# A change to a kernel

A Trainium2 kernel in Tile for eight cores. Each change is traced through the code before it is run; then its result is given, and at the end why.

## The inputs

From the reference program:

~~~python
kernel_name = 'mk_flamingo_gated_d1_seqx_r4_f37d0c'
~~~

The reference program's inputs, by name, type and shape, before any split over the cores:

~~~text
x: bfloat16 [32, 128, 256]
ctx_1024: bfloat16 [32, 128, 256]
g_xattn: bfloat16 [1]
g_ffn: bfloat16 [1]
L0_xattn_w_q: bfloat16 [256, 256]
L0_xattn_b_q: bfloat16 [256]
L0_xattn_w_k: bfloat16 [256, 256]
L0_xattn_b_k: bfloat16 [256]
L0_xattn_w_v: bfloat16 [256, 256]
L0_xattn_b_v: bfloat16 [256]
L0_xattn_w_o: bfloat16 [256, 256]
L0_xattn_b_o: bfloat16 [256]
L0_ffn_W1: bfloat16 [8, 256, 1024]
L0_ffn_b1: bfloat16 [8, 1024]
L0_ffn_W2: bfloat16 [8, 1024, 256]
L0_ffn_b2: bfloat16 [8, 256]
L0_ffn_Wr: bfloat16 [256, 8]
L0_ffn_br: bfloat16 [8]
~~~

## The kernel

This version passes the check below. Parts that the changes do not touch are left out, as marked.

~~~python
import concourse.bass as bass
import concourse.tile as tile
from concourse import mybir
from concourse.masks import make_identity
from concourse.libnrt import CoreAddress, get_dma_mask_from_physical, logical_to_physical_core_id
BF = mybir.dt.bfloat16
# ... lines 7 to 12 stand in the diff
NEG = -1.0e30
def input_shard_spec():
    s8 = ("core_a", "core_b", "hbm")
    return {"x": (s8, None, None), "ctx_1024": (s8, None, None)}
def gather_to_rank0(tc, cc, out, every, ob):
    nc = tc.nc
    out_v = out.rearrange("(r b) s d -> b s r d", b=4)
    for arm in tc.SwitchCoreId([mybir.EngineType.Pool, mybir.EngineType.SP]):
        r = arm.logical % 8
        first = arm.logical - r
        me = int(arm) % 128
        if r:
            to = logical_to_physical_core_id(first, arm.node_id_4)
            addr = CoreAddress.from_physical(to)
            mask = get_dma_mask_from_physical(me, to)
            for b in range(4):
                cc.remote_dma(every[:, b, r], ob[:, b], remote_sem=cc.sems[b], pid=addr.pnc,
                              routing_id=addr.rid, dma_engine_mask=mask)
        else:
            cc.wait_entry_barrier(synchronizes=[])
            inc = sum(bin(get_dma_mask_from_physical(logical_to_physical_core_id(first + p, arm.node_id_4), me)
                          ).count("1") for p in range(1, 8))
            nc.sync.dma_start(out=out_v[0, :, 0], in_=ob[:, 0])
            for b in range(4):
                cc.wait_inc(cc.sems[b], inc, acquire=[every[:, b]])
                if b:
                    nc.sync.dma_start(out=out_v[b, :, 0], in_=ob[:, b])
                nc.sync.dma_start(out=out_v[b, :, 1:8], in_=every[:, b, 1:8])
def kernel(tc, ins, outs):
    nc = tc.nc
    out = outs[0]
    with (
        tc.tile_pool(name="cst", bufs=1) as cst,
        tc.tile_pool(name="big", bufs=1) as big,
        tc.tile_pool(name="wk", bufs=2) as wk,
    ):
        fr_cm = tc.tile_pool(name="fr", bufs=1)
        fr = fr_cm.__enter__()
        ps_cm = tc.tile_pool(name="ps", bufs=1, space=bass.MemoryType.PSUM)
        ps = ps_cm.__enter__()
        ET = mybir.EngineType
        wn = {k: cst.tile([128, 2, 256], BF, name=f"w{k}n") for k in "qkvo"}
        def load_w(eng, k):
            eng.dma_start(out=wn[k][:], in_=ins[f"L0_xattn_w_{k}"].rearrange("(t p) d -> p t d", p=128))
        load_w(nc.scalar, "k")
        xt = fr.tile([128, 4, 256], BF, name="xt")
        nc.sync.dma_start(out=xt[:], in_=ins["x"].rearrange("b s d -> s b d"))
        g0 = cst.tile([128, 2], BF, name="g0")
        nc.gpsimd.dma_start(out=g0[:, 0:1], in_=ins["g_xattn"][:].unsqueeze(0).to_broadcast([128, 1]))
        nc.gpsimd.dma_start(out=g0[:, 1:2], in_=ins["g_ffn"][:].unsqueeze(0).to_broadcast([128, 1]))
        cx = fr.tile([128, 4, 256], BF, name="cx")
        nc.sync.dma_start(out=cx[:], in_=ins["ctx_1024"].rearrange("b s d -> s b d"))
        mh = cst.tile([128, 4], F32, name="mh")
        nc.vector.memset(mh[:], -0.5)
        warm = cst.tile([128, 4], F32, name="warm")
        nc.scalar.activation(warm[:], mh[:], AF.Tanh)
        load_w(nc.scalar, "q")
        load_w(nc.scalar, "v")
        bqk = cst.tile([4, 2, 4, 16], BF, name="bqk")
        for j, k in enumerate("qk"):
            nc.sync.dma_start(out=bqk[:, j], in_=ins[f"L0_xattn_b_{k}"].rearrange("(m i d) -> m i d", m=4, i=4))
        load_w(nc.sync, "o")
        bor = cst.tile([1, 256], BF, name="bor")
        nc.sync.dma_start(out=bor[:], in_=ins["L0_xattn_b_o"][:].unsqueeze(0))
        bvc = cst.tile([128, 2], BF, name="bvc")
        nc.sync.dma_start(out=bvc[:], in_=ins["L0_xattn_b_v"].rearrange("(t p) -> p t", p=128))
        boc = cst.tile([128, 2], BF, name="boc")
        nc.sync.dma_start(out=boc[:], in_=ins["L0_xattn_b_o"].rearrange("(t p) -> p t", p=128))
        brb = cst.tile([128, 8], BF, name="brb")
        nc.sync.dma_start(out=brb[:], in_=ins["L0_ffn_br"][:].unsqueeze(0).to_broadcast([128, 8]))
        wr = cst.tile([128, 2, 8], BF, name="wr")
        nc.sync.dma_start(out=wr[:], in_=ins["L0_ffn_Wr"].rearrange("(t p) e -> p t e", p=128))
        w1 = [big.tile([128, 2, 1024], BF, name=f"w1_{e}") for e in range(8)]
        w2 = [big.tile([128, 8, 256], BF, name=f"w2_{e}") for e in range(8)]
        b1n = cst.tile([64, 128], BF, name="b1n")
        b2n = cst.tile([8, 256], BF, name="b2n")
        for e in range(8):
            nc.sync.dma_start(out=w1[e][:], in_=ins["L0_ffn_W1"][e].rearrange("(t p) h -> p t h", p=128))
            nc.sync.dma_start(out=w2[e][:], in_=ins["L0_ffn_W2"][e].rearrange("(c p) d -> p c d", p=128))
# ... lines 92 to 99 stand in the diff
        wT = {}
        for k in "kq":
            wT[k] = cst.tile([128, 2, 16, 32], BF, name=f"w{k}T")
            nc.vector.memset(wT[k][:], 0.0)
        nc.vector.memset(bpad[:], 0.0)
        nc.vector.memset(bpad[:, 1, :, 16:17], 1.0)
        wT["v"] = cst.tile([128, 2, 256], BF, name="wvT")
        wT["o"] = cst.tile([128, 2, 256], BF, name="woT")
        NM = [fr.tile([128, 4, 4, 32], BF, name=f"NM{b}") for b in range(4)]
        nc.vector.memset(NM[0][:], 0.0)
        nc.vector.memset(NM[1][:], 0.0)
        ones = cst.tile([128, 128], BF, name="ones")
        crow = cst.tile([128, 256], BF, name="crow")
        row0 = cst.tile([128, 128], BF, name="row0")
        msk = big.tile([128, 5, 8], BF, name="msk")
        mk = cst.tile([128, 128], BF, name="mk")
        mk4 = mk[:].unsqueeze(1).to_broadcast([128, 4, 128])
# ... lines 117 to 131 stand in the diff
        QT = fr.tile([128, 4, 512], BF, name="QT")
        KT = fr.tile([128, 4, 512], BF, name="KT")
        qb = cst.tile([128, 2, 4], F32, name="qb")
        xn = fr.tile([128, 4, 256], BF, name="xn")
        x2 = big.tile([128, 4, 256], F32, name="x2")
        x2n = big.tile([128, 4, 256], BF, name="x2n")
        lg = big.tile([128, 4, 8], F32, name="lg")
        mx = big.tile([128, 4, 8], F32, name="mx")
        nws = cst.tile([128, 8], F32, name="nws")
        M = cst.tile([128, 2, 8], BF, name="M")
        wrg = cst.tile([128, 2, 8], BF, name="wrg")
        lgx = cst.tile([128, 4, 8], F32, name="lgx")
        pms = cst.tile([128, 5, 8], F32, name="pms")
        pws = cst.tile([128, 8], F32, name="pws")
        mv2 = cst.tile([128, 4, 2], F32, name="mv2")
        rs2 = cst.tile([128, 4], F32, name="rs2")
        nmr = cst.tile([128, 4], F32, name="nmr")
        mv1 = cst.tile([128, 4, 2], F32, name="mv1")
        rs1 = cst.tile([128, 4], F32, name="rs1")
        PTs = [fr.tile([128, 4, 4, 128], BF, name=f"PT{b}") for b in range(4)]
        def pool_constants():
            nc.gpsimd.memset(mk[:], 0.0)
            nc.gpsimd.affine_select(out=mk[:], in_=mk[:], compare_op=A.is_ge, fill=NEG, base=0,
                                    pattern=[[-1, 128]], channel_multiplier=1)
            for b in range(4):
                nc.gpsimd.memset(Va[b][:, :, 16:17], 1.0)
            nc.gpsimd.memset(ones[:], 1.0)
            nc.gpsimd.memset(crow[:], 0.0)
            nc.gpsimd.memset(row0[:], 0.0)
            nc.gpsimd.memset(row0[0:1], 1.0)
            nc.gpsimd.memset(mkT[:], 0.0)
            nc.gpsimd.affine_select(out=mkT[:], in_=mkT[:], compare_op=A.is_ge, fill=NEG, base=0,
                                    pattern=[[1, 128]], channel_multiplier=-1)
# ... lines 165 to 186 stand in the diff
            nc.vector.tensor_scalar(rs, var, 1e-5, None, A.add)
            nc.gpsimd.tensor_tensor(rs, rs, mh[:, 0:n], A.pow)
        def ln1_stats(h):
            st1 = wk.tile([128, 2, 6], F32, name="st1", tag="st1")
            j0 = 2 * h
            for j in range(2):
                nc.vector.bn_stats(st1[:, j], xt[:, j0 + j])
            for j in range(2):
                nc.vector.bn_aggr(mv1[:, j0 + j], st1[:, j])
            rstd(rs1[:, j0:j0 + 2], mv1[:, j0:j0 + 2, 1], 2)
        def ln1_apply(h):
            for j in (2 * h, 2 * h + 1):
                nc.vector.tensor_scalar(xn[:, j], xt[:, j], mv1[:, j, 0:1], rs1[:, j:j + 1], A.subtract, A.mult)
        def transpose_pair(src_ap, tag="mm"):
            pt = psum([128, 2, 2, 128], BF, "pt", tag)
            for dt in range(2):
                for j in range(2):
                    nc.tensor.transpose(pt[:, dt, j], src_ap[:, j, dt * 128:(dt + 1) * 128], ident[:])
            return pt
        def halves(dst, h):
            return dst[:, :, 256 * h:256 * h + 256].rearrange("p t (j c) -> p t j c", j=2)
        def heads_evict(k, pt):
            nc.scalar.copy(wT[k][:, :, :, 0:16], pt[:].rearrange("p t j (h d) -> p t (j h) d", d=16))
        def project(k, m, src, tag):
            p = psum([128, 512], F32, "p" + k, tag)
            for t in range(2):
                nc.tensor.matmul(p[:], wT[k][:, t, 4 * m:4 * m + 4], src[:, t], start=t == 0, stop=t == 1)
            return p
        sb, tb, pos_, pxs, st = {}, {}, {}, {}, {}
        def S(b, g):
            tok = slice(128 * b, 128 * b + 128)
            t_ = sb[b, g] = [psum([128, 4, 128], F32, "s", "s") for _ in range(2)]
            for ii in range(2):
                nc.tensor.matmul(t_[ii][:], ident[:], mk4, start=True, stop=False)
            for m in range(4):
                for ii in range(2):
                    r = slice(64 * g + 32 * ii, 64 * g + 32 * ii + 32)
                    nc.tensor.matmul(t_[ii][:, m], QT[r, m, tok], KT[r, m, tok], start=False, stop=m == 3)
        def R(b, i):
            nc.vector.tensor_reduce(NM[b][:, :, i, 16:17], sb[b, i // 2][i % 2][:], axis=AX.X, op=A.max,
                                    negate=True)
        def N(b):
            pn = sb[b, "n"] = psum([128, 4, 128], BF, "pn", "mm")
            for m in range(4):
                nc.tensor.transpose(pn[:, m], NM[b][:, m].rearrange("p i d -> p (i d)"), ident[:])
        def Q(b):
            q2 = sb[b, "q"] = wk.tile([128, 4, 128], BF, name="Q2")
            nc.vector.tensor_tensor(q2[:], sb[b, "n"][:], QT[:, :, 128 * b:128 * b + 128], A.add)
        def fill(n):
            for _ in range(n):
                pf = psum([128, 512], F32, "pf", "t")
                nc.tensor.matmul(pf[:], ident[:], mk4, start=True, stop=True)
        def T0(b, g, tag, warm=0):
            t_ = tb[b, g] = [psum([128, 4, 128], F32, "sT", tag) for _ in range(2)]
            for _ in range(warm):
                nc.tensor.matmul(t_[0][:], ident[:], mkT4, start=True, stop=True)
            for ii in range(2):
                nc.tensor.matmul(t_[ii][:], ident[:], mkT4, start=True, stop=False)
        def T(b, g, tag="t"):
            tok = slice(128 * b, 128 * b + 128)
            pre = (b, g) in tb
            t_ = tb[b, g] if pre else [psum([128, 4, 128], F32, "sT", tag) for _ in range(2)]
            tb[b, g] = t_
            for m in range(4):
                for ii in range(2):
                    r = slice(64 * g + 32 * ii, 64 * g + 32 * ii + 32)
                    nc.tensor.matmul(t_[ii][:, m], KT[r, m, tok], sb[b, "q"][r, m], start=not pre,
                                     stop=m == 3 if pre else True)
        def E(b, g):
            for ii in range(2):
                P = PTs[b][:, 2 * g + ii]
                nc.scalar.activation(P, tb[b, g][ii][:], AF.Exp)
                if (b, g) != (3, 1):
                    nc.gpsimd.affine_select(out=P, in_=P, compare_op=A.is_ge, fill=0.0, base=0,
                                            pattern=[[0, 4], [1, 128]], channel_multiplier=-1)
        def V(b):
            po = pos_[b] = psum([128, 16, 17], F32, "po", "mm")
            for i in range(4):
                for m in range(4):
                    nc.tensor.matmul(po[:, 4 * m + i], PTs[b][:, i, m], Va[b][:, 4 * m + i], start=True, stop=True)
        def O(b):
            po = pos_[b]
            ri = wk.tile([128, 16], F32, name="ri")
            nc.vector.reciprocal(ri[:], po[:, :, 16])
            o = st[b, "O"] = wk.tile([128, 16, 16], BF, name="O")
            nc.vector.tensor_tensor(o[:], po[:, :, 0:16], ri[:].unsqueeze(2).to_broadcast([128, 16, 16]), A.mult)
        def P(b, vec=False):
            o = st[b, "O"]
            pt = psum([128, 2, 128], BF, "ptO", "mm")
            for t in range(2):
                nc.tensor.transpose(pt[:, t], o[:, 8 * t:8 * t + 8].rearrange("p h d -> p (h d)"), ident[:])
            OT = st[b, "OT"] = wk.tile([128, 2, 128], BF, name="OT")
            if vec:
                nc.vector.tensor_copy(OT[:], pt[:])
            else:
                nc.scalar.copy(OT[:], pt[:])
        def X0(h):
            px = psum([128, 2, 256], F32, "px", "s")
            nc.tensor.matmul(px[:], ident[:], xt[:, 2 * h:2 * h + 2], start=True, stop=False)
            nc.tensor.matmul(px[:], row0[:], crow[:].unsqueeze(1).to_broadcast([128, 2, 256]), start=False,
                             stop=True)
            for j in range(2):
                st[2 * h + j, "px"] = px[:, j]
        def X(b):
            OT, px = st[b, "OT"], st[b, "px"]
            for t in range(2):
                nc.tensor.matmul(px, OT[:, t], wT["o"][:, t], start=False, stop=t == 1, skip_group_check=True)
            pl = st[b, "pl"] = psum([128, 8], F32, "pl", "mm")
            for t in range(2):
                nc.tensor.matmul(pl[:], OT[:, t], M[:, t], start=t == 0, stop=t == 1)
        def B(b):
            st2 = wk.tile([128, 6], F32, name="st2")
            nc.vector.bn_stats(st2[:], st[b, "px"])
            nc.vector.tensor_tensor(lgx[:, b], lgx[:, b], st[b, "pl"][:], A.add)
            nc.vector.bn_aggr(mv2[:, b], st2[:])
        def C(h):
            r = slice(2 * h, 2 * h + 2)
            rstd(rs2[:, r], mv2[:, r, 1], 2)
            for b in (2 * h, 2 * h + 1):
                nc.vector.scalar_tensor_tensor(lg[:, b], nws[:], mv2[:, b, 0:1], lgx[:, b], A.mult, A.add)
        def D(h):
            r = slice(2 * h, 2 * h + 2)
            two = (2 * h, 2 * h + 1)
            for b in two:
                nc.vector.scalar_tensor_tensor(lg[:, b], lg[:, b], rs2[:, b:b + 1], brb[:], A.mult, A.add)
            for b in two:
                nc.vector.max(mx[:, b], lg[:, b])
            nc.vector.scalar_tensor_tensor(nmr[:, r], mv2[:, r, 0], -1.0, rs2[:, r], A.mult, A.mult)
            nc.vector.tensor_tensor(msk[:, r], lg[:, r], mx[:, r, 1:2].to_broadcast([128, 2, 8]), A.is_ge)
# ... lines 316 to 322 stand in the diff
                pb_ = st["rc"] = psum([128, 512], F32, "prc", "mm")
                pm = pb_[:, 0:64].rearrange("p (a e) -> p a e", e=8)
                for t in range(2):
                    for c in range(2):
                        nc.tensor.matmul(pm[:, t], wn["o"][:, c, 128 * t:128 * t + 128], wr[:, c], start=c == 0,
                                         stop=c == 1)
                for c in range(2):
                    nc.tensor.matmul(pm[:, 2], ones[:], wr[:, c], start=c == 0, stop=c == 1)
                for b in range(4):
                    for c in range(2):
                        nc.tensor.matmul(pm[:, 3 + b], xnT[:, c, 128 * b:128 * b + 128], wr[:, c], start=c == 0,
                                         stop=c == 1)
                for t in range(2):
                    nc.tensor.matmul(pb_[0:1, 256:512], bvc[:, t:t + 1], wT["o"][:, t], start=t == 0, stop=t == 1)
                nc.scalar.mul(M[:], pm[:, 0:2], tg[:, 0:1])
                nc.scalar.copy(pms[:], pm[:, 2:7])
                return
            pb_ = st["rc"]
            pw_ = pb_[:, 64:72]
            for t in range(2):
                nc.tensor.matmul(pw_, bvc[:, t:t + 1].to_broadcast([128, 128]), M[:, t], start=t == 0, stop=False)
            for c in range(2):
                nc.tensor.matmul(pw_, boc[:, c:c + 1].to_broadcast([128, 128]), wrg[:, c], start=False,
                                 stop=c == 1)
        def router_constants3():
            pb_ = st["rc"]
            nc.vector.tensor_copy(pws[:], pb_[:, 64:72])
            nc.vector.scalar_tensor_tensor(crow[0:1], bor[:], tg[0:1, 0:1], pb_[0:1, 256:512], A.mult, A.add)
        def router_constants2():
            nc.vector.tensor_scalar(nws[:], pms[:, 0], -1.0, None, A.mult)
            sd1 = wk.tile([128, 4], F32, name="sd1")
            nc.vector.reciprocal(sd1[:], rs1[:])
            t1 = wk.tile([128, 4, 8], F32, name="t1")
            nc.vector.tensor_tensor(lgx[:], pms[:, 1:5], sd1[:].unsqueeze(2).to_broadcast([128, 4, 8]), A.mult)
            nc.vector.tensor_tensor(t1[:], nws[:].unsqueeze(1).to_broadcast([128, 4, 8]),
                                    mv1[:, :, 0:1].to_broadcast([128, 4, 8]), A.mult)
            nc.vector.tensor_tensor(t1[:], pws[:].unsqueeze(1).to_broadcast([128, 4, 8]), t1[:], A.subtract)
            nc.vector.tensor_tensor(lgx[:], lgx[:], t1[:], A.add)
        with tc.manual_schedule(engines={ET.PE, ET.Activation, ET.DVE}):
            for _ in range(6):
                pw0 = psum([128, 512], F32, "pw0", "t")
                nc.tensor.matmul(pw0[:], wT["k"][:, 0, 0:4], wT["k"][:, 0], start=True, stop=True)
            ln1_stats(0)
            ln1_stats(1)
            heads_evict("k", transpose_pair(wn["k"][:]))
            pool_constants()
            pc = [transpose_pair(cx[:, 2 * h:2 * h + 2]) for h in range(2)]
            nc.scalar.copy(halves(cxT[:], 0), pc[0][:])
            nc.vector.tensor_copy(halves(cxT[:], 1), pc[1][:])
            heads_evict("q", transpose_pair(wn["q"][:], "t"))
            nc.vector.tensor_copy(bpad[:, :, :, 0:16], bqk[:])
            pb0 = psum([128, 2, 4], BF, "pb0", "t")
            for j in range(2):
                nc.tensor.transpose(pb0[:, j], bpad[:, j].rearrange("p i d -> p (i d)"), ident[0:4, 0:4])
            ln1_apply(0)
            nc.vector.tensor_scalar(qb[:, 0], pb0[:, 0], 0.25, None, A.mult)
            nc.vector.tensor_copy(qb[:, 1], pb0[:, 1])
            ln1_apply(1)
            def k_evict(m, p, vec=False):
                if vec:
                    nc.vector.tensor_scalar(KT[:, m], p[:], qb[:, 1, m:m + 1], None, A.add)
                else:
                    nc.scalar.activation(KT[:, m], p[:], AF.Identity, bias=qb[:, 1, m:m + 1])
            def q_evict(m, p, vec):
                if vec:
                    nc.vector.tensor_scalar(QT[:, m], p[:], 0.25, qb[:, 0, m:m + 1], A.mult, A.add)
# ... lines 389 to 402 left out
            def VV(b, tag):
                pv = psum([128, 256], F32, "pv", tag)
# ... lines 405 to 407 left out
                nc.scalar.copy(Va[b][:, :, 0:16], pv[:].rearrange("p (h d) -> p h d", d=16))
            S(0, 0)
            S(0, 1)
            R(0, 0)
            R(0, 1)
            VV(0, "t")
            VV(1, "t")
            S(1, 0)
            R(0, 2)
            R(0, 3)
            nc.scalar.activation(tg[:], g0[:], AF.Tanh)
            N(0)
            pwo = transpose_pair(wn["o"][:])
            nc.scalar.mul(halves(wT["o"][:], 0), pwo[:], tg[:, 0:1])
            nc.scalar.mul(wrg[:], wr[:], tg[:, 0:1])
            S(1, 1)
            R(1, 0)
            Q(0)
            R(1, 1)
            T(0, 0)
            E(0, 0)
            router_constants(0)
            VV(2, "mm")
            S(2, 0)
            R(1, 2)
            R(1, 3)
            T(0, 1)
            E(0, 1)
            N(1)
            router_constants(1)
            S(2, 1)
            R(2, 0)
            Q(1)
            R(2, 1)
            VV(3, "mm")
            T(1, 0)
            E(1, 0)
            S(3, 0)
            R(2, 2)
            R(2, 3)
            router_constants3()
            T(1, 1)
            E(1, 1)
            N(2)
            S(3, 1)
            R(3, 0)
            Q(2)
            R(3, 1)
            V(0)
            T(2, 0)
            E(2, 0)
            T(2, 1, "s")
            E(2, 1)
            V(1)
            R(3, 2)
            O(0)
            R(3, 3)
            T0(3, 1, "s", 3)
            N(3)
            O(1)
            Q(3)
            T(3, 0)
            E(3, 0)
# ... lines 471 to 476 stand in the diff
            X(0)
            X0(1)
            X(1)
            B(0)
            V(2)
            O(2)
            B(1)
            fill(2)
            P(2)
            C(0)
            V(3)
            O(3)
            X(2)
            fill(2)
            P(3)
# ... lines 492 to 648 stand in the diff
~~~

## The check

Each version is built for the chip and then run in the instruction-level simulator with its race detector on. The run must end, and the outputs must be finite and agree with the reference within bounds. A version can fail by a data race, a semaphore race, a deadlock, NaN or inf, wrong values, a read of memory that it has not written, or a refusal by the build. The simulator fills memory that was never written with NaN and refuses most reads of bytes that still belong to an earlier tile. Tile gives a tile its slot at its first write; tiles of one tag take their slots in the order in which the code first writes them, while other ready work may be reordered; a deadlock over slots is found when the kernel is built. The race detector takes semaphore waits and drains, with what follows from them, as order. Queue order serves between TensorE's matmuls and transposes, except in the row-tile case below; on another engine it does not order a compute instruction's write after an earlier compute instruction's read, whatever the distance. It also counts as data races, when nothing orders them, two engines on one PSUM bank and 32-partition quadrant, reads included; two matmuls from different row tiles of one tiling mode into one bank and quadrant; and two Pool instructions in which different Q7 cores both read or both write the same 16 partitions, the cores being counted from each operand's start partition. A wait on an engine's compute instruction covers its earlier compute instructions. Most reads of SBUF or PSUM bytes last written under another tensor's name are refused, padding included.

## Change 1, to the kernel above

~~~diff
--- before.py
+++ after.py
@@ -7,6 +7,7 @@
 F32 = mybir.dt.float32
 F16 = mybir.dt.float16
 I32 = mybir.dt.int32
+U16 = mybir.dt.uint16
 A = mybir.AluOpType
 AF = mybir.ActivationFunctionType
 AX = mybir.AxisListType
@@ -92,8 +93,8 @@
             if e == 0:
                 nc.sync.dma_start(out=b1n[:], in_=ins["L0_ffn_b1"].rearrange("e (c p) -> (e c) p", p=128))
                 nc.sync.dma_start(out=b2n[:], in_=ins["L0_ffn_b2"][:])
-        kr = {ET.PE: {1: nc.tensor.to_reg(1)}, ET.Activation: {1: nc.scalar.to_reg(1)},
-              ET.DVE: {k: nc.vector.to_reg(k) for k in (1, 2, 512)}}
+        kr = {et: {k: eng.to_reg(k) for k in (1, 2)}
+              for eng, et in ((nc.tensor, ET.PE), (nc.scalar, ET.Activation), (nc.vector, ET.DVE))}
         ident = cst.tile([128, 128], BF, name="ident")
         make_identity(nc, ident[:])
         bpad = cst.tile([4, 2, 4, 32], BF, name="bpad")
@@ -117,15 +118,20 @@
         mkT = cst.tile([128, 128], BF, name="mkT")
         mkT4 = mkT[:].unsqueeze(1).to_broadcast([128, 4, 128])
         Va = [fr.tile([128, 16, 17], BF, name=f"Va{b}") for b in range(4)]
-        io0 = cst.tile([128, 512], F16, name="io0")
         io1 = cst.tile([128, 512], F16, name="io1")
         ut = cst.tile([128, 128], BF, name="ut")
-        pid_i = cst.tile([128, 1], F32, name="pid_i")
-        AUX = cst.tile([128, 4, 136], BF, name="AUX")
-        Ycat = big.tile([128, 2, 1536], BF, name="Ycat")
-        RB = big.tile([128, 1536], BF, name="RB")
-        xe_t = [big.tile([128, 3, 512], BF, name=f"xe{k}") for k in range(3)]
-        ye_t = [big.tile([128, 2, 512], BF, name=f"ye{k}") for k in range(2)]
+        io16 = cst.tile([128, 16], F16, name="io16")
+        io64 = cst.tile([128, 64], F16, name="io64")
+        tid = cst.tile([128, 4], F16, name="tid")
+        sel_lo = cst.tile([128, 16], F16, name="sel_lo")
+        sel_hi = cst.tile([128, 8], F16, name="sel_hi")
+        xT = big.tile([128, 1536, 2], BF, name="xT")
+        XG = big.tile([128, 1536, 2], BF, name="XG")
+        YC = big.tile([128, 3072, 2], BF, name="YC")
+        ix1 = cst.tile([128, 65], U16, name="ix1")
+        ix2 = cst.tile([128, 4, 17], U16, name="ix2")
+        xe_t = [big.tile([128, 512, 2], BF, name=f"xe{k}") for k in range(3)]
+        ye_t = [big.tile([128, 512, 2], BF, name=f"ye{k}") for k in range(2)]
         tg = cst.tile([128, 2], F32, name="tg")
         cxT = fr.tile([128, 2, 512], BF, name="cxT")
         xnT = fr.tile([128, 2, 512], BF, name="xnT")
@@ -165,22 +171,21 @@
             nc.gpsimd.memset(NM[2][:], 0.0)
             nc.gpsimd.memset(NM[3][:], 0.0)
             nc.gpsimd.memset(msk[:, 4], 0.0)
-            nc.gpsimd.iota(io0[:], pattern=[[1, 512]], base=0, channel_multiplier=0,
+            nc.gpsimd.iota(io16[:], pattern=[[1, 16]], base=0, channel_multiplier=0,
+                           allow_small_or_imprecise_dtypes=True)
+            nc.gpsimd.iota(io64[:], pattern=[[1, 64]], base=0, channel_multiplier=0,
+                           allow_small_or_imprecise_dtypes=True)
+            nc.gpsimd.iota(tid[:], pattern=[[128, 4]], base=0, channel_multiplier=1,
                            allow_small_or_imprecise_dtypes=True)
             nc.gpsimd.iota(io1[:], pattern=[[1, 512]], base=1, channel_multiplier=0,
                            allow_small_or_imprecise_dtypes=True)
             nc.gpsimd.affine_select(out=ut[:], in_=ones[:], compare_op=A.is_gt, fill=0.0, base=0,
                                     pattern=[[1, 128]], channel_multiplier=-1)
-            nc.gpsimd.iota(pid_i[:], pattern=[[0, 1]], base=0, channel_multiplier=1,
-                           allow_small_or_imprecise_dtypes=True)
-            nc.gpsimd.memset(AUX[:], 0.0)
-            nc.gpsimd.tensor_copy(AUX[:, :, 32:40], pid_i[:].unsqueeze(1).to_broadcast([128, 4, 8]))
-            for j in range(4):
-                nc.gpsimd.memset(AUX[:, j, 64:72], float(j))
-            for t_ in xe_t:
-                nc.gpsimd.memset(t_[:, 2], 0.0)
-            for t_ in ye_t:
-                nc.gpsimd.memset(t_[:], 0.0)
+            for t_ in (xT[:, 0:512], xT[:, 1024:1536], XG[:, 1026:1536], ye_t[0][:], ye_t[1][:],
+                       YC[:, 0:1024], YC[:, 2048:3072]):
+                nc.gpsimd.memset(t_, 0.0)
+            nc.gpsimd.memset(ix1[:, 64:65], 1024)
+            nc.gpsimd.memset(ix2[:, :, 16:17], 2048)
         def psum(shape, dt, nm, tag):
             return ps.tile(shape, dt, name=nm, tag=tag, bufs={"s": 4, "t": 2, "mm": 2}[tag])
         def rstd(rs, var, n):
@@ -316,7 +321,13 @@
             for b in two:
                 nc.scalar.activation(x2n[:, b], st[b, "px"], AF.Identity, bias=nmr[:, b:b + 1],
                                      scale=rs2[:, b:b + 1])
-            for b in two:
+        def TX(b):
+            pt = psum([128, 2, 128], BF, "ptX", "mm")
+            for t in range(2):
+                nc.tensor.transpose(pt[:, t], x2n[:, b, 128 * t:128 * t + 128], ident[:])
+            nc.scalar.copy(xT[:, 512 + 128 * b:640 + 128 * b].rearrange("p c t -> p t c"), pt[:])
+        def X2(h):
+            for b in (2 * h, 2 * h + 1):
                 nc.scalar.copy(x2[:, b], st[b, "px"])
         def router_constants(part):
             if part == 0:
@@ -471,6 +482,9 @@
             T(3, 1)
             E(3, 1)
             router_constants2()
+            with nc.allow_low_precision("0/1 rows"):
+                nc.vector.tensor_reduce(sel_lo[:], ident[:].rearrange("p (h l) -> p l h", l=16), axis=AX.X, op=A.add)
+                nc.vector.tensor_reduce(sel_hi[:], ident[:].rearrange("p (h l) -> p h l", l=16), axis=AX.X, op=A.add)
             P(0, True)
             P(1, True)
             X0(0)
@@ -492,157 +506,195 @@
             D(0)
             B(2)
             X(3)
-            fill(6)
             B(3)
+            TX(0)
+            TX(1)
+            X2(0)
+            pp = psum([128, 5, 8], F32, "pp", "mm")
+            nc.tensor.matmul(pp[:], ones[:], msk[:, 4:5].to_broadcast([128, 5, 8]), start=True, stop=False)
+            def count(i):
+                nc.tensor.matmul(pp[:, i + 1:5], ones[:], msk[:, i:i + 1].to_broadcast([128, 4 - i, 8]),
+                                 start=False, stop=False, skip_group_check=True)
+            count(0)
+            count(1)
+            pb1 = psum([128, 80], BF, "pb1", "mm")
+            nc.tensor.transpose(pb1[:, 0:64], b1n[:], ident[0:64, 0:64])
+            for t in range(2):
+                nc.tensor.transpose(pb1[:, 64 + 8 * t:72 + 8 * t], b2n[:, 128 * t:128 * t + 128], ident[0:8, 0:8])
+            b1T = cst.tile([128, 80], F32, name="b1T")
+            nc.scalar.copy(b1T[:], pb1[:])
             C(1)
+            fill(4)
             D(1)
-        pp = ps.tile([128, 5, 8], F32, name="pp", tag="t", bufs=2)
-        nc.tensor.matmul(pp[:], ones[:], msk[:, 4:5].to_broadcast([128, 5, 8]), start=True, stop=False)
-        for i in range(4):
-            nc.tensor.matmul(pp[:, i + 1:5], ones[:], msk[:, i:i + 1].to_broadcast([128, 4 - i, 8]),
-                             start=False, stop=False, skip_group_check=True)
-        nc.tensor.matmul(pp[:], ut[:], msk[:], start=False, stop=True)
-        ci = big.tile([1, 2, 8], I32, name="ci")
-        nc.vector.tensor_scalar(ci[:, 0], pp[0:1, 4], 1.0, None, A.max)
-        pos1 = big.tile([128, 4, 8], F32, name="pos1")
-        nc.vector.scalar_tensor_tensor(pos1[:], pp[:, 0:4], 1.0, msk[:, 0:4], A.add, A.mult)
-        G0 = wk.tile([128, 4, 512], BF, name="G", tag="G", bufs=2)
-        for j in range(4):
-            nc.vector.tensor_scalar(G0[:, j], io1[:], pos1[:, j, 0:1], None, A.is_equal)
-        cb = big.tile([1, 2, 8], F32, name="cb")
-        nc.vector.tensor_copy(cb[:, 0], pp[0:1, 4])
-        cum = big.tile([1, 8], F32, name="cum")
-        nc.vector.tensor_tensor_scan(cum[:], ones[0:1, 0:8], cb[:, 0], 0.0, A.mult, A.add)
-        nc.vector.tensor_tensor(cb[:, 1], cum[:], cb[:, 0], A.subtract)
-        nc.vector.tensor_scalar(ci[:, 1], cb[:, 1], 1024.0, None, A.min)
-        why = "counts and bases come from 0/1 masks over 512 tokens"
-        _, cnts = nc.values_load_multi_w_load_instructions(
-            ci[:, 0], engines=[ET.PE, ET.Activation, ET.DVE], min_val=1, max_val=512,
-            skip_runtime_bounds_check_because=why)
-        _, bases = nc.values_load_multi_w_load_instructions(
-            ci[:, 1], engines=[ET.DVE], min_val=0, max_val=1024, skip_runtime_bounds_check_because=why)
-        ew = big.tile([128, 4, 8], F32, name="ew")
-        nc.vector.tensor_tensor(ew[:], lg[:], mx[:, :, 0:1].to_broadcast([128, 4, 8]), A.subtract)
-        nc.scalar.activation(ew[:], ew[:], AF.Exp)
-        nc.vector.tensor_tensor(ew[:], ew[:], msk[:, 0:4], A.mult)
-        sm = big.tile([128, 4], F32, name="sm")
-        nc.vector.tensor_reduce(sm[:], ew[:], axis=AX.X, op=A.add)
-        nc.vector.reciprocal(sm[:], sm[:])
-        nc.vector.tensor_scalar(sm[:], sm[:], tg[:, 1:2], None, A.mult)
-        nc.vector.tensor_tensor(AUX[:, :, 0:8], ew[:], sm[:].unsqueeze(2).to_broadcast([128, 4, 8]), A.mult)
-        pb1 = ps.tile([128, 64], BF, name="pb1", tag="mm", bufs=2)
-        nc.tensor.transpose(pb1[:], b1n[:], ident[0:64, 0:64])
-        b1T = cst.tile([128, 64], F32, name="b1T")
-        nc.scalar.copy(b1T[:], pb1[:])
+            count(2)
+            count(3)
+            nc.tensor.matmul(pp[:], ut[:], msk[:], start=False, stop=True)
+            ew = big.tile([128, 4, 8], F32, name="ew")
+            nc.vector.tensor_tensor(ew[:], lg[:], mx[:, :, 0:1].to_broadcast([128, 4, 8]), A.subtract)
+            nc.scalar.activation(ew[:], ew[:], AF.Exp)
+            TX(2)
+            TX(3)
+            ci = big.tile([1, 2, 8], I32, name="ci")
+            nc.vector.tensor_scalar(ci[:, 0], pp[0:1, 4], 1.0, None, A.max)
+            pos1 = big.tile([128, 4, 8], F32, name="pos1")
+            nc.vector.scalar_tensor_tensor(pos1[:], pp[:, 0:4], 1.0, msk[:, 0:4], A.add, A.mult)
+            G0 = wk.tile([128, 4, 512], BF, name="G", tag="G", bufs=2)
+            for j in range(4):
+                nc.vector.tensor_scalar(G0[:, j], io1[:], pos1[:, j, 0:1], None, A.is_equal)
+            cum = big.tile([128, 8], F32, name="cum")
+            nc.vector.tensor_tensor_scan(cum[:], ones[:, 0:8], pp[:, 4], 0.0, A.mult, A.add)
+            base = big.tile([128, 8], F32, name="base")
+            nc.vector.tensor_tensor(base[:], cum[:], pp[:, 4], A.subtract)
+            nc.vector.tensor_scalar(ci[:, 1], base[0:1], 1024.0, None, A.min)
+            why = "counts and bases come from 0/1 masks over 512 tokens"
+            _, cnts = nc.values_load_multi_w_load_instructions(
+                ci[:, 0], engines=[ET.PE, ET.Activation, ET.DVE], min_val=1, max_val=512,
+                skip_runtime_bounds_check_because=why)
+            _, bases = nc.values_load_multi_w_load_instructions(
+                ci[:, 1], engines=[ET.DVE], min_val=0, max_val=1024, skip_runtime_bounds_check_because=why)
+            abs1 = big.tile([128, 4, 8], F32, name="abs1")
+            top = big.tile([128, 4, 8], F32, name="top")
+            sl = big.tile([128, 3, 8], I32, name="sl")
+            oh_lo = big.tile([128, 8, 16], F16, name="oh_lo")
+            oh_hi = big.tile([128, 8, 64], F16, name="oh_hi")
+            sh = big.tile([128, 8, 8], F16, name="sh")
+            def token_slots():
+                bm = wk.tile([128, 4, 8], F32, name="bm")
+                nc.vector.tensor_tensor(bm[:], msk[:, 0:4], base[:].unsqueeze(1).to_broadcast([128, 4, 8]), A.mult)
+                nc.vector.tensor_tensor(abs1[:], pos1[:], bm[:], A.add)
+                for j in range(4):
+                    nc.vector.max(top[:, j], abs1[:, j])
+            def slot_digits():
+                nc.vector.tensor_scalar(sl[:, 0].rearrange("p (j a) -> p j a", a=2), top[:, :, 0:2], 1.0, None,
+                                        A.subtract)
+                nc.vector.tensor_scalar(sl[:, 1], sl[:, 0], 15, None, A.bitwise_and)
+                nc.vector.tensor_scalar(sl[:, 2], sl[:, 0], 4, None, A.arith_shift_right)
+                nc.vector.tensor_tensor(oh_lo[:], sl[:, 1].unsqueeze(2).to_broadcast([128, 8, 16]),
+                                        io16[:].unsqueeze(1).to_broadcast([128, 8, 16]), A.is_equal)
+                nc.vector.tensor_tensor(oh_hi[:], sl[:, 2].unsqueeze(2).to_broadcast([128, 8, 64]),
+                                        io64[:].unsqueeze(1).to_broadcast([128, 8, 64]), A.is_equal)
+                lo4 = oh_lo[:].rearrange("p (j a) l -> p j (a l)", a=2)
+                nc.vector.tensor_tensor(lo4, lo4, tid[:].unsqueeze(2).to_broadcast([128, 4, 32]), A.mult)
         ps_cm.__exit__(None, None, None)
         fr_cm.__exit__(None, None, None)
         bk_cm = tc.tile_pool(name="bk", bufs=1, reuse_waits="tile")
         bk = bk_cm.__enter__()
         ps2_cm = tc.tile_pool(name="ps2", bufs=1, space=bass.MemoryType.PSUM, reuse_waits="tile")
         ps = ps2_cm.__enter__()
-        shp = {}
+        shp, hTs, pys, phs = {}, {}, {}, {}
+        wgt = big.tile([128, 4, 2], F32, name="wgt")
         def set_shapes(e):
-            pr, ar, vr = nc.tensor.shape_register(e), nc.scalar.shape_register(e), nc.vector.shape_register(e)
-            v2 = nc.vector.shape_register(8 + e)
-            one = (kr[ET.DVE][1], kr[ET.DVE][1])
-            n1, s5 = (kr[ET.DVE][1], cnts[e]), kr[ET.DVE][512]
-            nc.vector.move_shape([vr, v2], [[n1, one, one, one], [n1, (s5, kr[ET.DVE][2]), one, one]])
-            for eng, reg, et in ((nc.tensor, pr, ET.PE), (nc.scalar, ar, ET.Activation)):
-                k1 = kr[et][1]
-                eng.move_shape([reg], [[(k1, cnts[e]), (k1, k1), (k1, k1), (k1, k1)]])
-            shp[e] = (pr, ar, vr, v2)
-        hTs = {}
-        def gather(e):
-            set_shapes(e)
-            pr, ar, vr, v2 = shp[e]
+            shp[e] = {}
+            for eng, et in ((nc.tensor, ET.PE), (nc.scalar, ET.Activation), (nc.vector, ET.DVE)):
+                n, k1, k2 = cnts[e], kr[et][1], kr[et][2]
+                one = (k1, k1)
+                regs = shp[e][et] = [eng.shape_register(2 * e), eng.shape_register(2 * e + 1)]
+                eng.move_shape(regs, [[(k1, n), one, one, one], [(k2, n), one, one, one]])
+        def onehot(e):
+            vr = shp[e][ET.DVE][0]
             G = wk.tile([128, 4, 512], BF, name="G", tag="G", bufs=2) if e else G0
             for j in range(4 if e else 0):
                 nc.vector.tensor_scalar(G[:, j].shape_from_register(vr), io1[:].shape_from_register(vr),
                                         pos1[:, j, e:e + 1], None, A.is_equal)
-            pg = ps.tile([128, 3, 512], F32, name="pg", tag="pg", bufs=1)
-            for k in range(3):
-                for j in range(4):
-                    lhs = x2n[:, j, 128 * k:128 * k + 128] if k < 2 else AUX[:, j, e:e + 128]
-                    nc.tensor.matmul(pg[:, k].shape_from_register(pr), lhs, G[:, j].shape_from_register(pr),
-                                     start=j == 0, stop=j == 3)
-            xe = xe_t[e % 3]
-            nc.vector.tensor_copy(xe[:, 0:2].shape_from_register(v2), pg[:, 0:2].shape_from_register(v2))
-            nc.vector.tensor_copy(xe[:, 2].shape_from_register(vr), pg[:, 2].shape_from_register(vr))
-            nc.vector.tensor_copy(RB[:, bass.ds(bases[e], 512)], xe[:, 2])
-        pys = {}
+            return G
+        def gather(e, G):
+            pr, (vr, v2) = shp[e][ET.PE][0], shp[e][ET.DVE]
+            pg = ps.tile([128, 2, 512], F32, name="pg", tag="py", bufs=2)
+            for j in range(4):
+                for k in range(2):
+                    nc.tensor.matmul(pg[:, k].shape_from_register(pr), x2n[:, j, 128 * k:128 * k + 128],
+                                     G[:, j].shape_from_register(pr), start=j == 0, stop=j == 3)
+            for k in range(2):
+                nc.vector.tensor_copy(xe_t[e % 3][:, :, k].shape_from_register(v2), pg[:, k].shape_from_register(vr))
+        def take(e):
+            nc.vector.tensor_copy(xe_t[e % 3][:], XG[:, bass.ds(bases[e], 512)])
         def ffn1_chunk(e, c):
-            pr, ar, vr, v2 = shp[e]
-            xe = xe_t[e % 3]
+            (pr, pr2), ar = shp[e][ET.PE], shp[e][ET.Activation][0]
             if c == 0:
                 hTs[e] = wk.tile([128, 8, 512], BF, name="hT", tag="hT", bufs=2)
-            ph = ps.tile([128, 512], F32, name="ph", tag="ph", bufs=3)
+            ph = ps.tile([128, 512], F32, name="ph", tag="ph", bufs=4)
             for t in range(2):
                 nc.tensor.matmul(ph[:].shape_from_register(pr), w1[e][:, t, 128 * c:128 * c + 128],
-                                 xe[:, t].shape_from_register(pr), start=t == 0, stop=t == 1)
+                                 xe_t[e % 3][:, :, t].shape_from_register(pr2), start=t == 0, stop=t == 1)
             nc.scalar.activation(hTs[e][:, c].shape_from_register(ar), ph[:].shape_from_register(ar),
                                  AF.Gelu, bias=b1T[:, 8 * e + c:8 * e + c + 1])
         def ffn2_chunk(e, c):
-            pr, ar, vr, v2 = shp[e]
+            pr, (vr, v2) = shp[e][ET.PE][0], shp[e][ET.DVE]
             if c == 0:
-                pys[e] = ps.tile([128, 2, 512], F32, name="py", tag="py", bufs=1)
+                pys[e] = ps.tile([128, 2, 512], F32, name="py", tag="py", bufs=2)
             for t in range(2):
                 nc.tensor.matmul(pys[e][:, t].shape_from_register(pr), w2[e][:, c, 128 * t:128 * t + 128],
                                  hTs[e][:, c].shape_from_register(pr), start=c == 0, stop=c == 7)
             if c == 7:
                 ye = ye_t[e % 2]
-                nc.vector.tensor_copy(ye[:].shape_from_register(v2), pys[e][:].shape_from_register(v2))
-                nc.vector.tensor_copy(Ycat[:, :, bass.ds(bases[e], 512)], ye[:])
-        def slot_tables():
-            pr_ = ps.tile([128, 8, 128], BF, name="pr_", tag="pg", bufs=1)
-            for k in range(8):
-                nc.tensor.transpose(pr_[:, k], RB[:, 128 * k:128 * k + 128], ident[:])
-            nc.vector.tensor_copy(sc[:], pr_[:].rearrange("p k (a c) -> p k a c", c=32)[:, :, 0:3, 0])
-            nc.vector.scalar_tensor_tensor(tid[:], sc[:, :, 2], 128.0, sc[:, :, 1], A.mult, A.add)
-            for k in range(8):
-                nc.vector.tensor_scalar(GT[:, k], io0[:], tid[:, k:k + 1], None, A.is_equal)
-        def b2_term(b):
-            pw = ps.tile([8, 128], BF, name="pw", tag="ph", bufs=3)
-            nc.tensor.transpose(pw[:], AUX[:, b, 0:8], ident[:])
-            wT8 = wk.tile([8, 128], BF, name="wT8")
-            nc.vector.tensor_copy(wT8[:], pw[:])
-            pb = ps.tile([128, 256], F32, name="pb", tag="ph", bufs=3)
-            nc.tensor.matmul(pb[:], wT8[:], b2n[:], start=True, stop=True)
-            nc.vector.tensor_tensor(x2[:, b], pb[:], x2[:, b], A.add)
-        sc = big.tile([128, 8, 3], F32, name="sc")
-        tid = big.tile([128, 8], F32, name="tid")
-        GT = bk.tile([128, 8, 512], BF, name="GT")
-        gather(0)
-        gather(1)
-        for c in range(8):
-            ffn1_chunk(0, c)
-        for e in range(8):
-            if e + 2 < 8:
-                gather(e + 2)
-            if e == 6:
-                slot_tables()
-            for c in range(8):
-                if e + 1 < 8:
-                    ffn1_chunk(e + 1, c)
-                if 2 <= e < 6 and c == 4:
-                    b2_term(e - 2)
-                ffn2_chunk(e, c)
-        Yn = bk.tile([128, 8, 256], BF, name="Yn")
-        for k in range(8):
-            pt = ps.tile([128, 256], BF, name="ptY", tag="ph", bufs=3)
-            for t in range(2):
-                nc.tensor.transpose(pt[:, 128 * t:128 * t + 128], Ycat[:, t, 128 * k:128 * k + 128], ident[:])
-            if k % 2:
-                nc.scalar.mul(Yn[:, k], pt[:], sc[:, k, 0:1])
-            else:
-                nc.vector.tensor_scalar(Yn[:, k], pt[:], sc[:, k, 0:1], None, A.mult)
+                for t in range(2):
+                    nc.vector.tensor_scalar(ye[:, :, t].shape_from_register(v2), pys[e][:, t].shape_from_register(vr),
+                                            b1T[:, 64 + 8 * t + e:65 + 8 * t + e], None, A.add)
+                nc.vector.tensor_copy(YC[:, bass.ds(1024 + bases[e], 512)], ye[:])
+        def index_lists():
+            pi = ps.tile([128, 2, 64], F32, name="pi", tag="ph", bufs=4)
+            for q in range(8):
+                nc.tensor.matmul(pi[:, 0], oh_lo[:, q].unsqueeze(1).to_broadcast([128, 8, 16]), oh_hi[:, q],
+                                 start=q == 0, stop=q == 7)
+            nc.tensor.matmul(pi[:, 1], sel_lo[:].unsqueeze(1).to_broadcast([128, 8, 16]), sh[:], start=True, stop=True)
+            nc.vector.tensor_scalar(ix1[:, 0:64], pi[:, 0], 2.0, 1024.0, A.mult, A.add)
+            nc.vector.tensor_scalar(ix2[:, :, 0:16], pi[:, 1].rearrange("p (j c) -> p j c", c=16), 2.0, 2048.0,
+                                    A.mult, A.add)
+            for a, b in ((0, 384), (384, 768), (768, 1026)):
+                nc.gpsimd.indirect_copy(XG[:, a:b], xT[:], ix1[:, a // 16:(b + 15) // 16], True)
+        def slot_rows():
+            nc.vector.tensor_tensor(sh[:], sel_hi[:].unsqueeze(1).to_broadcast([128, 8, 8]),
+                                    sl[:, 0].unsqueeze(2).to_broadcast([128, 8, 8]), A.mult)
+        def gate_weights():
+            nc.vector.tensor_tensor(ew[:], ew[:], msk[:, 0:4], A.mult)
+            sm = wk.tile([128, 4], F32, name="sm")
+            nc.vector.tensor_reduce(sm[:], ew[:], axis=AX.X, op=A.add)
+            nc.vector.reciprocal(sm[:], sm[:])
+            nc.vector.tensor_scalar(sm[:], sm[:], tg[:, 1:2], None, A.mult)
+            nc.vector.tensor_tensor(ew[:], ew[:], sm[:].unsqueeze(2).to_broadcast([128, 4, 8]), A.mult)
+            for a in range(2):
+                eq = wk.tile([128, 4, 8], F32, name="eq")
+                nc.vector.tensor_tensor(eq[:], abs1[:], top[:, :, a:a + 1].to_broadcast([128, 4, 8]), A.is_equal)
+                nc.vector.tensor_tensor(eq[:], eq[:], ew[:], A.mult)
+                nc.vector.tensor_reduce(wgt[:, :, a], eq[:], axis=AX.X, op=A.add)
+        with tc.manual_schedule(engines={ET.PE, ET.Activation, ET.DVE}):
+            set_shapes(0)
+            set_shapes(1)
+            gather(0, G0)
+            token_slots()
+            G1 = onehot(1)
+            for c in range(4):
+                ffn1_chunk(0, c)
+            slot_digits()
+            slot_rows()
+            gather(1, G1)
+            for c in range(4, 8):
+                ffn1_chunk(0, c)
+            index_lists()
+            for e in range(2, 8):
+                set_shapes(e)
+            for e in range(8):
+                for c in range(8):
+                    if e + 1 < 8:
+                        ffn1_chunk(e + 1, c)
+                    ffn2_chunk(e, c)
+                    if c == 3 and e + 2 < 8:
+                        take(e + 2)
+                if e == 0:
+                    gate_weights()
         ob = bk.tile([128, 4, 256], BF, name="ob")
         every = bk.tile([128, 4, 8, 256], BF, name="every")
         with tc.collective(replica_groups=[list(range(8))], shared_outs=[every[:]], sems=4) as cc:
             for b in range(4):
-                pc = ps.tile([128, 256], F32, name="pc", tag="ph", bufs=3)
-                for k in range(8):
-                    nc.tensor.matmul(pc[:], GT[:, k, 128 * b:128 * b + 128], Yn[:, k], start=k == 0, stop=k == 7)
-                nc.vector.tensor_tensor(ob[:, b], pc[:], x2[:, b], A.add)
+                yg = bk.tile([128, 258, 2], BF, name=f"yg{b}")
+                nc.gpsimd.indirect_copy(yg[:], YC[:], ix2[:, b], True)
+                pt = ps.tile([128, 2, 256], BF, name="ptY", tag="ph", bufs=4)
+                for a in range(2):
+                    for t in range(2):
+                        nc.tensor.transpose(pt[:, a, 128 * t:128 * t + 128], yg[:, 128 * a:128 * a + 128, t], ident[:])
+                acc = wk.tile([128, 256], F32, name="acc")
+                nc.vector.scalar_tensor_tensor(acc[:], pt[:, 0], wgt[:, b, 0:1], x2[:, b], A.mult, A.add)
+                nc.vector.scalar_tensor_tensor(ob[:, b], pt[:, 1], wgt[:, b, 1:2], acc[:], A.mult, A.add)
             gather_to_rank0(tc, cc, out, every, ob)
         ps2_cm.__exit__(None, None, None)
         bk_cm.__exit__(None, None, None)
~~~

### Trace

1. Hunks, in order.
 - U16 dtype name.
 - `kr` now holds registers 1 and 2 on three engines.
 - SBUF: io0, pid_i, AUX, Ycat and RB go. io16, io64, tid, sel_lo, sel_hi, xT [128,1536,2], XG [128,1536,2], YC [128,3072,2], ix1 and ix2 come. xe and ye become [128,512,2].
 - pool_constants: new iotas and memsets of xT, XG, YC, ye, ix1, ix2.
 - D(h) loses the line head over its x2 copy. New functions are TX(b) (tag "mm") and X2(h), which now holds that copy.
 - sel_lo and sel_hi reductions of ident.
 - Tail of phase one: TX, X2, pp and pb1 (tag "mm"), counts, token slots.
 - Phase two: tags "py" (2 bufs) and "ph" (4 bufs), gather by matmul for e = 0, 1 and by `take` for e ≥ 2, index_lists, gate_weights.
 - Final loop: indirect_copy of YC, transposes, two scalar_tensor_tensor into ob.

2. Space. xT and XG are 6144 bytes each, YC 12288, so 24576 added. Ycat 6144, RB 3072, xe 9216 − 6144 = 3072, io0 1024 and AUX 1088 go. In bk, GT 8192 and Yn 4096 give way to yg, 4 × 1032 = 4128. Net growth is about 2 KiB while bk lives. PSUM phase two: "py" 2 × 2 banks + "ph" 4 × 1 bank = 8 banks. That equals the eight banks.

3. Phase one tag "mm" has 2 slots. The order of first writes is pl(3), TX(0), TX(1), pp, pb1, TX(2), TX(3). Could PE stall for ever on TX(3) if it must take pp's slot? pp's last matmul, `nc.tensor.matmul(pp[:], ut[:], msk[:], start=False, stop=True)`, stands before TX(2) on PE. Its readers (ci, pos1, cum, base) are on DVE and need no result of TX(3). TX(2) can use pb1's slot, freed by `nc.scalar.copy(b1T[:], pb1[:])`. DVE's earlier work needs only D(1). No cycle.

4. pp accumulation. The first matmul has start=True over all 40 columns with msk[:,4], which is memset to 0. The following ones have start=False in the same bank and add. count(0), count(1) precede D(1) but need only msk of h = 0. `count(2)` and `count(3)` follow D(1). While pp is live, TX's pt lies in another bank of the tag. The sum holds.

5. Index arithmetic. pi[:,0] has partition lo (repeated 8 times) and column hi, and holds the token id at slot 16·hi + lo. ix1 = 2·token + 1024, the flat element of xT row 512 + token, at most 2046 of 3072. Ids to 511 and slots to 1023 are exact in F16. sh is [p, q, h]; column q·8 + h with q = 2j + a splits as j and c = 8a + h, so entry c·16 + l is a·128 + p. ix2 = 2·slot + 2048, the flat element of YC row 1024 + slot. The pieces (0,384), (384,768), (768,1026) take ix1 columns 0–24, 24–48, 48–65; column 64 is memset to 1024. 17 columns give 272 entries for 258 outputs.

6. Are XG, YC and ye written before reading? XG rows 0–1025 come from indirect_copy and 1026–1535 from memset. `take` reads bases[e] + 512 ≤ 1536. YC 0–1023 and 2048–3071 are memset. Rows 1024–2047 are covered because 1024 slots are dealt out contiguously and each expert writes 512 rows from its base, later experts overwriting the tail. ye is memset, so its full-width copy reads defined bytes. xT 0–511 and 1024–1535 are memset, and 512–1023 come from TX(0) to TX(3).

7. Rings in phase two. xe_t[e % 3]: gather(0), gather(1), then take(2) at e = 0, c = 3, into buffer 2. take(3) at e = 1 writes buffer 0, last read by ffn1(0). At e = 5 take(7) writes buffer 1, last read by ffn1(4). hT has 2 slots: ffn1(e+1, 0) takes the one that ffn2(e−1) has finished with. py takes pg0, pg1, py0, py1 in order, each evicted before reuse two tiles later. Shape registers 2e and 2e+1 reach 15, the same top index as `8 + e` before.

8. New operands. The `pp[:, 4]` scan and the `base` subtraction each have one PSUM tensor input, and `pt[:, 0]` with wgt and x2 likewise. The Trainium skill allows VectorE at most one PSUM tensor input and reads at any dtype. indirect_copy takes SBUF operands only, which suits GpSimd. The Trainium skill does not state indirect_copy's own limits; nothing printed contradicts its use.

9. The moved copy: who writes x2 now? The old D(h) ended with `for b in two:` over `nc.scalar.copy(x2[:, b], st[b, "px"])`, so D(0) wrote rows 0 and 1, and D(1) rows 2 and 3. After the change that line sits in X2(h), `for b in (2 * h, 2 * h + 1):`, and D(h) ends at the x2n activation.

10. Calls of X2. After `TX(0)`, `TX(1)` stands `X2(0)`, which writes x2[:, 0] and x2[:, 1]. After D(1) come count(2), count(3), the ut matmul, ew, `TX(2)`, `TX(3)`, then `ci = ...`. No `X2(1)` stands there, nor in the rest of the block, nor in phase two. The lines left out lie between q_evict and the body of VV, early in the schedule, before X0(1) first writes px of h = 1; a copy there could not serve.

11. Any other writer of x2[:, 2:4]? The removed b2_term did a read-modify-write of x2; it is gone, its term now going through the bias b1T[:, 64 + ...]. pool_constants does not memset x2. So bytes 2048–4095 of x2 in every partition have no writer. The tile lives in pool big, opened at the start and never released, so no earlier tile left data there.

12. The reader: `nc.vector.scalar_tensor_tensor(acc[:], pt[:, 0], wgt[:, b, 0:1], x2[:, b], A.mult, A.add)`. For b = 0 and 1 x2 is defined. For b = 2 it reads x2[:, 2], never written, and for b = 3 x2[:, 3]. The value would be NaN fill.

13. Remaining places. gate_weights uses msk, ew, abs1 and top, all written before. `b1T` at 64 + 8t + e reads the b2n transpose, columns 64–79, written. No wait is lost by removing slot_tables, since its buffers went with it.

14. Weighing. The tags, indices, rings and operands close. The missing copy for h = 1 is certain on every schedule: the final loop reads two thirds-of-the-way rows b = 2 and 3 of x2 that nothing writes. The forecast is a read of never-written memory; if it is reported only by its consequence it would appear as NaN.

Verdict before the run: it reads memory that it has not written, or goes out of bounds (chance of passing: 3 in 100).

### Result

The version was refused by the build.

~~~text
AssertionError: matmul: the stationary operand (lhsT) lowers to [[128, 128], [0, 8], [1, 16]], which must be a [K, M] pattern with exactly one free dimension (got 3 dims including the partition dim); slice or rearrange lhsT so its free dims merge (the compiler back end: "RHS AP can only have one free dimension")
~~~

## Trying a fix

The refused operand starts [128, 128]: a partition step of 128 elements, the row of `oh_lo` (8 × 16), and 128 partitions. Then [0, 8] and [1, 16] come from `oh_lo[:, q].unsqueeze(1).to_broadcast([128, 8, 16])` in `index_lists`. A zero step outside a run of 16 cannot merge, so lhsT has two free dims where one is allowed. The `sel_lo` matmul added beside it has the same form. Eight stored copies of their 16 columns, whose dims merge into 128, would serve both; shrinking the operand alone would leave most output partitions without indices. DVE copies into `oh_r` and `sel_r` supply them. Separately, steps 9 to 12 hold: no `X2(1)` writes rows 2 and 3 of `x2`, so the call is restored after `TX(3)`.

~~~diff
--- before.py
+++ after.py
@@ -125,4 +125,5 @@
         tid = cst.tile([128, 4], F16, name="tid")
         sel_lo = cst.tile([128, 16], F16, name="sel_lo")
+        sel_r = cst.tile([128, 8, 16], F16, name="sel_r")
         sel_hi = cst.tile([128, 8], F16, name="sel_hi")
         xT = big.tile([128, 1536, 2], BF, name="xT")
@@ -485,4 +486,5 @@
             with nc.allow_low_precision("0/1 rows"):
                 nc.vector.tensor_reduce(sel_lo[:], ident[:].rearrange("p (h l) -> p l h", l=16), axis=AX.X, op=A.add)
+                nc.vector.tensor_copy(sel_r[:], sel_lo[:].unsqueeze(1).to_broadcast([128, 8, 16]))
                 nc.vector.tensor_reduce(sel_hi[:], ident[:].rearrange("p (h l) -> p h l", l=16), axis=AX.X, op=A.add)
             P(0, True)
@@ -535,4 +537,5 @@
             TX(2)
             TX(3)
+            X2(1)
             ci = big.tile([1, 2, 8], I32, name="ci")
             nc.vector.tensor_scalar(ci[:, 0], pp[0:1, 4], 1.0, None, A.max)
@@ -557,4 +560,5 @@
             sl = big.tile([128, 3, 8], I32, name="sl")
             oh_lo = big.tile([128, 8, 16], F16, name="oh_lo")
+            oh_r = big.tile([128, 8, 8, 16], F16, name="oh_r")
             oh_hi = big.tile([128, 8, 64], F16, name="oh_hi")
             sh = big.tile([128, 8, 8], F16, name="sh")
@@ -576,4 +580,5 @@
                 lo4 = oh_lo[:].rearrange("p (j a) l -> p j (a l)", a=2)
                 nc.vector.tensor_tensor(lo4, lo4, tid[:].unsqueeze(2).to_broadcast([128, 4, 32]), A.mult)
+                nc.vector.tensor_copy(oh_r[:], oh_lo[:].unsqueeze(2).to_broadcast([128, 8, 8, 16]))
         ps_cm.__exit__(None, None, None)
         fr_cm.__exit__(None, None, None)
@@ -635,7 +640,7 @@
             pi = ps.tile([128, 2, 64], F32, name="pi", tag="ph", bufs=4)
             for q in range(8):
-                nc.tensor.matmul(pi[:, 0], oh_lo[:, q].unsqueeze(1).to_broadcast([128, 8, 16]), oh_hi[:, q],
+                nc.tensor.matmul(pi[:, 0], oh_r[:, q].rearrange("p r l -> p (r l)"), oh_hi[:, q],
                                  start=q == 0, stop=q == 7)
-            nc.tensor.matmul(pi[:, 1], sel_lo[:].unsqueeze(1).to_broadcast([128, 8, 16]), sh[:], start=True, stop=True)
+            nc.tensor.matmul(pi[:, 1], sel_r[:].rearrange("p r l -> p (r l)"), sh[:], start=True, stop=True)
             nc.vector.tensor_scalar(ix1[:, 0:64], pi[:, 0], 2.0, 1024.0, A.mult, A.add)
             nc.vector.tensor_scalar(ix2[:, :, 0:16], pi[:, 1].rearrange("p (j c) -> p j c", c=16), 2.0, 2048.0,
~~~

Each stationary operand is now 128 adjacent F16 elements, with the same values in the same columns. The copies add 2048 and 256 bytes per partition, which the space total should bear. `X2(1)` reads `px` before its PSUM pool closes. The remaining risk lies in what the build had not reached: the limits of `indirect_copy`, operands with register shapes and a step of two, or a race in phase two. A pass is somewhat more likely than not. Chance of passing: 66 in 100.

The patched version was refused by the build.

~~~text
(IndirectCopy: I-1556)Source Kernel "test_kernel:timed_kernel"File "kernel.py",line 695 [INTERNAL_ERROR] [NCC_IXCG864] ISA check failed - Please open a support ticket at https:/issues/new. You may also be able to obtain more information using the 'XLA_IR_DEBUG' and 'XLA_HLO_DEBUG' environment variables.
~~~

### A second try, on top of the first

The first fault is gone: no matmul is refused, and one that it hid now shows. The message names an IndirectCopy, I-1556 at line 695, and no rule. The diff's numbering with the five added lines puts 695 at the `indirect_copy` from `YC` into `yg`. It shares 258 outputs and 17 index columns with the last `XG` copy. Two things differ. Its source `YC[:]` is 3072 × 2 = 6144 elements against 3072 in `xT`. Its lists `ix2[:, b]` start at 34b bytes, against 0, 48 and 96 in `ix1`. Which of the two breaks the check is an inference, so the repair removes both: the window `YC[:, 512:2048]` has 3072 elements and puts slot s at 1024 + 2s, at most 3070, and rows of 32 indices start every 64 bytes.

~~~diff
--- before.py
+++ after.py
@@ -131,5 +131,5 @@
         YC = big.tile([128, 3072, 2], BF, name="YC")
         ix1 = cst.tile([128, 65], U16, name="ix1")
-        ix2 = cst.tile([128, 4, 17], U16, name="ix2")
+        ix2 = cst.tile([128, 4, 32], U16, name="ix2")
         xe_t = [big.tile([128, 512, 2], BF, name=f"xe{k}") for k in range(3)]
         ye_t = [big.tile([128, 512, 2], BF, name=f"ye{k}") for k in range(2)]
@@ -187,5 +187,5 @@
                 nc.gpsimd.memset(t_, 0.0)
             nc.gpsimd.memset(ix1[:, 64:65], 1024)
-            nc.gpsimd.memset(ix2[:, :, 16:17], 2048)
+            nc.gpsimd.memset(ix2[:, :, 16:17], 1024)
         def psum(shape, dt, nm, tag):
             return ps.tile(shape, dt, name=nm, tag=tag, bufs={"s": 4, "t": 2, "mm": 2}[tag])
@@ -644,5 +644,5 @@
             nc.tensor.matmul(pi[:, 1], sel_r[:].rearrange("p r l -> p (r l)"), sh[:], start=True, stop=True)
             nc.vector.tensor_scalar(ix1[:, 0:64], pi[:, 0], 2.0, 1024.0, A.mult, A.add)
-            nc.vector.tensor_scalar(ix2[:, :, 0:16], pi[:, 1].rearrange("p (j c) -> p j c", c=16), 2.0, 2048.0,
+            nc.vector.tensor_scalar(ix2[:, :, 0:16], pi[:, 1].rearrange("p (j c) -> p j c", c=16), 2.0, 1024.0,
                                     A.mult, A.add)
             for a, b in ((0, 384), (384, 768), (768, 1026)):
@@ -693,5 +693,5 @@
             for b in range(4):
                 yg = bk.tile([128, 258, 2], BF, name=f"yg{b}")
-                nc.gpsimd.indirect_copy(yg[:], YC[:], ix2[:, b], True)
+                nc.gpsimd.indirect_copy(yg[:], YC[:, 512:2048], ix2[:, b, 0:17], True)
                 pt = ps.tile([128, 2, 256], BF, name="ptY", tag="ph", bufs=4)
                 for a in range(2):
~~~

The refused copy now has the source size, output count and index count of the last `XG` copy, and 16-byte-aligned lists like it. Rows 512 to 2047 of `YC` are all written, and every index stays inside the window. The larger `ix2` costs about 120 bytes per partition. The remaining risk is that the refusal rests on something that all the indirect copies share, or that the first simulated run shows a race or wrong values. Chance of passing: 62 in 100.

The patched version passed the check.

The simulated run confirms that the patched version builds and gives right values; it was not run on a chip. The patch cures both refusals, keeps the whole change and adds DVE copies. No run tested `YC[:, 512:2048]`, the 32-index rows of `ix2` or `X2(1)` alone, so the run does not show which of the first two the ISA check required. "Two things differ" is incomplete: the destinations differ too, `yg[:]` against `XG[:, 768:1026]`.

## Why change 1 failed

The deciding rule comes from the first message: lhsT must lower to exactly one free dimension. Where both counts are above 1, an outer step merges only if it equals the inner step times the inner count. Before the change each printed lhsT met this: `bvc[:, t:t + 1].to_broadcast([128, 128])` is one step-0 dimension, and `wT[k][:, t, 4 * m:4 * m + 4]` is one contiguous run of 128.

The second refusal is an ISA check on an `indirect_copy`. No run isolates its limit. For the copies into `yg`, the runs bear out only that a 3072-element source together with lists starting 64 bytes apart is accepted.

On a chip. The build refuses this version, so no program exists and nothing reaches a chip.

The trace in hindsight. Step 8, "New operands", checked VectorE's PSUM inputs and accepted `indirect_copy` on the memory it uses, but wrote out no matmul operand. Step 5 had accepted "partition lo (repeated 8 times)" without asking how the repeat reaches lhsT. Step 14's "operands close" was therefore false, and the second refusal showed that the copies of `YC` did not close either.

The missing copy of steps 9 to 12 agrees with the printed lines, and the patched version adds `X2(1)` after `TX(3)`. Its effect in the failing version was not run, because the build stops first; ranking it first was the error.

Step 2's total was taken where the pressure is lower. The printed `fr` tiles come to 41088 bytes per partition against 22560 for `bk`, and during `fr` the listed buffers grow by 24576 − 14400 = 10176 bytes, not about 2 KiB. Even while `bk` lives, about 2 KiB is too low, since it leaves out new tiles such as `oh_hi` (1024 bytes) and the two buffers of `acc` (2048 bytes). The space still sufficed, since the patched version builds with larger tiles. Step 5's flat-element reading of the indices is borne out in the simulator by the values of the patched version.

To carry over. When a change adds a matmul whose lhsT is a view (sliced, rearranged, unsqueezed or broadcast), write out its step and count pairs and check that the free dimensions merge into one. Do this before tracing what the values mean. Where several calls of a new instruction differ in source size or list offset, trace each of them by itself.
